# A change to a kernel

A Trainium2 kernel in raw Bass. Each change is traced through the code before it is run; then its result is given, and at the end why.

## The inputs

The reference program's inputs, by name, type and shape:

~~~text
L0_attn_hidden: float32 [4, 1024, 256]
L0_attn_Wq: float32 [256, 256]
L0_attn_Wk: float32 [256, 256]
L0_attn_Wv: float32 [256, 256]
L0_attn_Wo: float32 [256, 256]
L0_ffn_gate_w: float32 [8, 256]
L0_ffn_lb_bias: float32 [8]
L0_ffn_expert_gate_w: float32 [8, 128, 256]
L0_ffn_expert_up_w: float32 [8, 128, 256]
L0_ffn_expert_down_w: float32 [8, 256, 128]
L0_ffn_shared_gate_w: float32 [256, 256]
L0_ffn_shared_up_w: float32 [256, 256]
L0_ffn_shared_down_w: float32 [256, 256]
~~~

## The kernel

This version passes the check below. Parts that the changes do not touch are left out, as marked.

~~~python
from contextlib import ExitStack
import concourse.bass as bass
from concourse import mybir
F32 = mybir.dt.float32
I32 = mybir.dt.int32
BF16 = mybir.dt.bfloat16
ALU = mybir.AluOpType
ACT = mybir.ActivationFunctionType
AX = mybir.AxisListType
P = 128
D = 256
KT = D // P
H, HD = 16, 16
WIN = 64
GT = 256
TPG = GT // P
BPG = GT // WIN
HPT = P // HD
QH = HPT // 2
E = 8
# ... lines 21 to 34 left out
def layer(nc, x, wqkvo, wgate, bias, wffn, identity, consts, out):
    T = x.shape[0]
    NT = T // P
    NG = T // GT
    GPB = 1024 // GT
    XC = 8
# ... lines 41 to 47 stand in the diff
        def sb(name, shape, dt=F32):
            return ctx.enter_context(nc.sbuf_tensor(name, shape, dt))
        def sem(name):
            return ctx.enter_context(nc.semaphore(name))
        xs = sb("xs", [P, NT, D])
        y = sb("y", [P, TPG, D])
        yT = sb("yT", [P, KT, GT])
        wA = sb("wA", [P, 4, KT, D])
        wF = sb("wF", [P, E + NS, 6 * P])
# ... lines 57 to 81 left out
        onesf = sb("onesf", [P, P])
        logits = sb("logits", [P, NT, E])
        biasb = sb("biasb", [P, E])
        cst = sb("cst", [P, NCONST])
        before = sb("before", [P, P], BF16)
        onesb = sb("onesb", [P, P], BF16)
# ... lines 88 to 91 left out
        sel = sb("sel", [P, NT, E], BF16)
        seen = sb("seen", [P, E], BF16)
        picked = sb("picked", [P, K + 1, TPG, E])
        slots = sb("slots", [P, TPG, E])
        slot = sb("slot", [P, GPB, K, TPG], I32)
        fill = sb("fill", [P, ZR])
        fill_at = sb("fill_at", [P, E], I32)
        counts = sb("counts", [P, 4, E])
# ... lines 100 to 105 stand in the diff
        ps = ctx.enter_context(nc.psum_tensor("ps", [P, 8, 512], F32))
# ... lines 107 to 115 stand in the diff
            for c in range(0, n * K * TPG * D, K * TPG * D)]
        NY = len(ya)
        zin = z[:, :, :, :].rearrange("p g t c -> p (g t) c")
        table = [probs[:, i, 0:NTS * E].rearrange("p (t e) -> p t e", e=E) for i in range(2)]
        esc = probs[:, 0, 640:640 + NT * E].rearrange("p (t e) -> p t e", e=E)
        token_sum = probs[:, 0, 896:896 + NT]
        wsum = probs[:, 1, 640:640 + E]
        few = probs[:, 1, 704:704 + E * NT].rearrange("p (e k) -> p e k", e=E)
# ... lines 124 to 129 stand in the diff
        s_x = [sem(f"x_loaded_{i}") for i in range(XC)]
        s_x0 = sem("first_x_loaded")
        s_w2 = sem("weights_vo_loaded")
        s_masks, s_bd2 = sem("masks_ready"), sem("first_q_by_other_heads")
# ... lines 134 to 151 left out
        s_nm, s_nh, s_nl = sem("neg_max"), sem("neg_max_hi"), sem("neg_max_lo")
# ... lines 153 to 159 left out
        s_lgp, s_lg = sem("logits_in_psum"), sem("logits_ready")
        s_tok = sem("tokens_numbered")
        s_pl = sem("places_step")
        s_rk, s_cum, s_sl, s_ix, s_sc = (sem("ranking_step"), sem("places_in_psum"), sem("places_copied"),
                                         sem("slots_ready"), [sem(f"rows_scattered_{i}") for i in range(GPB)])
        s_cnt, s_fo, s_fill, s_tab, s_tw = (sem("counts_in_psum"), sem("fill_places"), sem("tiles_filled"),
                                            sem("tile_table"), sem("tile_weights"))
# ... lines 167 to 173 left out
        s_esc = sem("router_scores")
        s_rt, s_cs, s_tot = sem("routing_step"), sem("column_sums"), sem("totals_in_psum")
        s_gu, s_sg = sem("gate_up_in_psum"), sem("silu_ready")
        s_hf = sem("hidden_ready")
        s_yd, s_acc, s_out = sem("ffn_out_in_psum"), sem("rows_accumulated"), sem("out_stored")
# ... lines 179 to 185 left out
        def after(eng, s, value):
            if not isinstance(value, int) or value > 0:
                eng.wait_ge(s, value)
        def weights_at(w):
            return (w + E) % NW
        def sweep(eng, step, prologue, epilogue):
            prologue()
            for g in range(NG):
                step(g, g // GPB, g % GPB, g % 2, min(g, 3), min(NG - 1 - g, 2))
            epilogue()
        def sweep_tiles(eng, tile, begin=None):
# ... lines 197 to 206 left out
        with nc.Block() as block:
            @block.sync
            def _(eng):
# ... lines 210 to 225 left out
                def load_weights(w):
                    eng.dma_start(wF[:, weights_at(w), :], wffn[:, weights_at(w), :]).then_inc(s_wf, 16)
# ... lines 228 to 234 left out
                def step(g, turn, place, par, old, ahead):
                    for n in range(BPG):
                        if ahead or n < BPG - 1:
                            load_mrow(BPG * g + n + 1, (n + 1) % 2)
                        if n == 1 and 4 <= g < NW + 2:
                            load_weights(g - 2)
                def prologue():
                    eng.wait_ge(s_pad, 1)
                    load_mrow(0, 0)
                def epilogue():
                    pass
# ... lines 246 to 253 stand in the diff
                for c in range(GPB):
                    eng.wait_ge(s_sc[c], 64 * NG // GPB)
                eng.wait_ge(s_tab, 1)
                row_regs = [eng.alloc_register(f"row_{m}") for m in range(8)]
                def rows_of(q):
                    eng.load(row_regs, tile_row[0:1, bass.ds(8 * q, 8)])
                def load_rows(q8, m8, first, last):
                    t, q, m = later(q8, m8, 0)
                    row = eng.snap(row_regs[m8], min_val=0, max_val=E * REGION)
                    after(eng, s_T, t - 7)
                    after(eng, s_ds, t - 7)
                    eng.dma_start(zin[:, m, :], z_slots[bass.ds(row, P), :]).then_inc(s_zin[m], 16)
# ... lines 266 to 271 left out
                for m in range(8):
                    eng.wait_ge(s_ysc[m], 16 * (NTS // 8))
# ... lines 274 to 282 left out
            def _(eng):
                count = [0]
                def chain(ins):
                    count[0] += 1
                    ins.then_inc(s_pool, 1)
                    eng.wait_ge(s_pool, count[0])
# ... lines 289 to 309 left out
                eng.memset(onesb[:, :], 1.0).then_inc(s_masks, 1)
# ... lines 311 to 313 left out
                chain(eng.tensor_copy(before[:, :], const("before")))
# ... lines 315 to 317 left out
                eng.memset(seen[:, :], 0.0).then_inc(s_setup, 1)
                eng.wait_ge(s_setup, 1)
                def places(G, c):
                    eng.wait_ge(s_rk, 7 * (G + 1))
                    eng.tensor_tensor(picked[:, K, :, :], chosen[:, G % 2, 0, :, :],
                                      const("expert").unsqueeze(1).to_broadcast([P, TPG, E]), ALU.mult).then_inc(s_pl, 1)
                    eng.wait_ge(s_sl, G + 1)
                    eng.tensor_tensor(picked[:, 0:K, :, :], slots[:, :, :].unsqueeze(1).to_broadcast([P, K, TPG, E]),
                                      chosen[:, G % 2, :, :, :], ALU.mult).then_inc(s_pl, 1)
                    eng.tensor_tensor(seen[:, :], seen[:, :], sel[:, TPG * G, :], ALU.add).then_inc(s_pl, 1)
                    eng.wait_ge(s_pl, 8 * G + 3)
                    eng.tensor_tensor(seen[:, :], seen[:, :], sel[:, TPG * G + 1, :], ALU.add).then_inc(s_pl, 1)
                    for n, w in ((5, 4), (6, 2), (7, 1)):
                        eng.tensor_tensor(picked[:, :, :, 0:w], picked[:, :, :, 0:w], picked[:, :, :, w:2 * w],
                                          ALU.add).then_inc(s_pl, 1)
                        eng.wait_ge(s_pl, 8 * G + n)
# ... lines 334 to 340 stand in the diff
                        for j in range(K):
                            eng.indirect_dma_start(z_slots, bass.IndirectOffsetOnAxis(ap=slot[:, c, j, t:t + 1], axis=0),
                                                   z[:, c, t, :], None, bounds_check=E * REGION - 1,
                                                   oob_is_err=False).then_inc(s_sc[c], 16)
                def step(g, turn, place, par, old, ahead):
# ... lines 346 to 352 stand in the diff
                        rstd_of(1, g)
                def prologue():
# ... lines 355 to 364 stand in the diff
                    t, q, m = later(q8, m8, 0)
                    wait_apart(eng, s_y1, t + 1)
                    wait_apart(eng, s_ds, t + 1)
                    eng.indirect_dma_start(y_rows, bass.IndirectOffsetOnAxis(ap=dest[:, m:m + 1], axis=0),
# ... lines 369 to 371 left out
                for g in range(NG):
                    rows = ya[g % NY]
                    eng.wait_ge(s_ya[g % NY], 16 * (g // NY + 1))
                    eng.tensor_tensor(rows[:, 0, :, :], rows[:, 0, :, :], rows[:, 1, :, :], ALU.add).then_inc(s_yy, 1)
            @block.tensor
            def _(eng):
                def bank(n):
                    return ps[:, n, :].rearrange("p (a c) -> p a c", a=2)
                def transposes(src, out_bank, s_done):
                    for k in range(KT):
                        for t in range(TPG):
                            mm = eng.transpose(bank(out_bank)[:, k, t * P:(t + 1) * P],
                                               src[:, t, k * P:(k + 1) * P], identf[:, :])
                    mm.then_inc(s_done, 1)
# ... lines 386 to 388 left out
                def q_of(G, chunks=range(KT), ks=range(KT)):
                    if 0 in chunks and 0 in ks:
                        eng.wait_ge(s_yT, G + 1)
                    for m in chunks:
                        for k in ks:
                            mm = eng.matmul(bank(BANK_A)[:, m, :], wA[:, 0, k, m * P:(m + 1) * P], yT[:, k, :],
# ... lines 395 to 397 left out
                def k_of(G, chunks=range(KT), ks=range(KT), to=BANK_A):
                    if 0 in chunks and 0 in ks and to == BANK_A:
                        eng.wait_ge(s_qs, G + 1)
                    for m in chunks:
                        for k in ks:
                            mm = eng.matmul(bank(to)[:, m, :], wA[:, 1, k, m * P:(m + 1) * P], yT[:, k, :],
# ... lines 404 to 406 left out
                def v_of(G, tiles=range(TPG), ks=range(KT), read=s_k):
                    if 0 in tiles and 0 in ks:
                        eng.wait_ge(read, G + 1)
                    for t in tiles:
                        for k in ks:
                            mm = eng.matmul(bank(BANK_A)[:, t, :], yT[:, k, t * P:(t + 1) * P], wA[:, 2, k, :],
# ... lines 413 to 450 left out
                def pvT_of(b):
                    eng.wait_ge(s_pvc, b + 1)
                    for c in range(KT):
                        mm = eng.transpose(ps[:, PV, (KT + c) * P:(KT + c + 1) * P], pvs[:, c * P:(c + 1) * P],
                                           identf[:, :])
                    mm.then_inc(s_pvT, 1)
                def oT_of(b):
                    eng.wait_ge(s_o, b + 1)
                    eng.transpose(o_T, o[:, :], identf[:, :]).then_inc(s_oTp, 1)
                def wo_of(G, tiles=range(TPG)):
# ... lines 461 to 463 left out
                    for t in tiles:
                        for c in range(2):
                            mm = eng.matmul(bank(BANK_B)[:, t, :], oT[:, c, 2 * t:2 * t + 2, :].rearrange("p b q -> p (b q)"),
# ... lines 467 to 473 left out
                def logits_of(G, tiles=range(TPG)):
                    if 0 in tiles:
                        eng.wait_ge(s_zT, G + 1)
                    for t in tiles:
                        for k in range(KT):
                            mm = eng.matmul(ps[:, BANK_B, E * t:E * (t + 1)], zT[:, G, k, t * P:(t + 1) * P],
                                            wG[:, k, :], start=k == 0, stop=k == KT - 1)
                    if TPG - 1 in tiles:
                        mm.then_inc(s_lgp, 1)
                def places_of(G):
                    eng.wait_ge(s_rk, 7 * (G + 1))
                    after(eng, s_ix, G)
                    one = [sel[:, bass.ds(TPG * G + t, 1), :].rearrange("p o e -> p (o e)") for t in range(TPG)]
                    out = [ps[:, RT, 256 + E * t:256 + E * (t + 1)] for t in range(TPG)]
                    eng.matmul(out[0], before[:, :], one[0], start=True, stop=False)
                    eng.matmul(out[0], onesb[:, :], seen[:, :], start=False, stop=True)
                    eng.matmul(out[1], before[:, :], one[1], start=True, stop=False)
                    eng.matmul(out[1], onesb[:, :], one[0], start=False, stop=False)
                    eng.matmul(out[1], onesb[:, :], seen[:, :], start=False, stop=True).then_inc(s_cum, 1)
                def step(g, turn, place, par, old, ahead):
                    for n in range(BPG):
# ... lines 495 to 507 left out
                        if old or n:
                            pv_of(b - 1, 1 - par if n == 0 else par, (n - 1) % BPG, old or n > 1)
                        project = (q_of, k_of, v_of)[n] if ahead and n < BPG - 1 else None
                        if project:
                            project(g + 1, (0,), (0,))
                        shift_of(b, g, n)
                        if n == 1 and not ahead:
# ... lines 515 to 520 stand in the diff
                            maxima_T(b + 1, n2)
                        if project:
                            project(g + 1, (0,), (1,))
                        if n == 3 and ahead and old >= 2:
                            eng.wait_ge(s_x2, TPG * g)
                            logits_of(g - 2, (0,))
# ... lines 527 to 535 left out
                        if n == 1 and not ahead:
                            eng.wait_ge(s_lg, g - 1)
# ... lines 538 to 545 left out
                def prologue():
# ... lines 547 to 563 left out
                    maxima_T(0, None)
                    eng.wait_ge(s_setup, 1)
                def gate_up(i):
# ... lines 567 to 576 stand in the diff
                    g, e = i // NS, i % NS
                    eng.wait_ge(s_hf, i + 1)
# ... lines 579 to 625 stand in the diff
                def weights(e, c0, c1):
                    return wF[:, bass.ds(e, 1), c0:c1].rearrange("p o c -> p (o c)")
                def rows_T(t, q, m):
                    eng.wait_ge(s_zin[m], 16 * (q + 1))
                    after(eng, s_z1, t - 1)
                    for k in range(KT):
                        mm = eng.transpose(ps[:, 4 + m % 2, k * P:(k + 1) * P], zin[:, m, k * P:(k + 1) * P], identf[:, :])
                    mm.then_inc(s_T, 1)
                def tile_gate_up(t, q, m, reg):
# ... lines 635 to 637 left out
                    for k in range(KT):
                        mm = eng.matmul(ps[:, m % 2, 0:2 * P], z1[:, m % 2, k * P:(k + 1) * P],
                                        weights(e, 2 * k * P, 2 * (k + 1) * P), start=k == 0, stop=k == KT - 1)
                    mm.then_inc(s_g1, 1)
                def hidden_T(t, q, m):
# ... lines 643 to 646 left out
                    eng.transpose(ps[:, 6 + m % 2, 0:P], h1[:, m % 2, 1, :], identf[:, :]).then_inc(s_hT, 1)
                def tile_down(t, q, m, reg):
                    e = eng.snap(expert_regs[reg % 8], min_val=0, max_val=E - 1)
                    eng.wait_ge(s_hTc, t + 1)
                    if t < 2:
                        eng.wait_ge(s_acc, GA - 1 + t)
# ... lines 653 to 655 left out
                def tile(q, m, first, last):
# ... lines 657 to 663 left out
                        experts_of(8 * q + 8, 0)
                    hidden_T(*later(q, m, 0))
                    if not (first and m == 0):
# ... lines 667 to 685 stand in the diff
                def flat(ap):
                    return ap.rearrange("p a k c -> p (a k c)")
                def copy_of(dst, src_bank, s_in, s_out, G):
                    eng.wait_ge(s_in, G + 1)
                    eng.copy(dst, ps[:, src_bank, :].rearrange("p (a c) -> p a c", a=2)).then_inc(s_out, 1)
# ... lines 691 to 701 left out
                def q_copy(G):
                    eng.wait_ge(s_qp, G + 1)
                    eng.copy(qs[:, :], ps[:, BANK_A, :]).then_inc(s_qs, 1)
# ... lines 705 to 712 left out
                def k_copy(G, par, at=BANK_A):
                    eng.wait_ge(s_kp, G + 1)
                    eng.copy(kT[:, par, :, 1:BPG + 1, :].rearrange("p k b c -> p k (b c)"),
                             ps[:, at, :].rearrange("p (a c) -> p a c", a=2)).then_inc(s_k, 1)
# ... lines 717 to 730 left out
                def step(g, turn, place, par, old, ahead):
                    for n in range(BPG):
# ... lines 733 to 753 left out
                        if n == 1 and ahead:
                            q_by_heads(g + 1, 1 - par, (3,))
                            eng.wait_ge(s_k, g + 1)
                            eng.copy(kT[:, 1 - par, :, 0, :], kT[:, par, :, BPG, :]).then_inc(s_halo, 1)
                        if n == 2 and ahead:
                            v_copy(g + 1, 1 - par, (1, 2, 3))
                def prologue():
                    copy_of(yT[:, :, :], BANK_A, s_yTp, s_yT, 0)
                    q_copy(0)
                    eng.wait_ge(s_const, 48)
                    k_copy(0, 0, BANK_B)
                    q_by_heads(0, 0, (0, 1), 1)
                    v_copy(0, 0)
# ... lines 767 to 791 stand in the diff
                    eng.activation(h1[:, m % 2, 0, :], ps[:, m % 2, 0:P], ACT.Silu).then_inc(s_s1, 1)
                def hidden_copy(t, q, m):
                    eng.wait_ge(s_hT, t + 1)
                    after(eng, s_d1, t - 1)
                    eng.copy(hT[:, m % 2, :], ps[:, 6 + m % 2, 0:P]).then_inc(s_hTc, 1)
                def scaled(t, q, m):
                    eng.wait_ge(s_d1, t + 1)
                    after(eng, s_ysc[m], 16 * q)
                    eng.activation(yo[:, m, :], ps[:, 2 + m % 2, 0:D], ACT.Copy, scale=tile_w[:, t:t + 1]).then_inc(s_y1, 1)
# ... lines 801 to 813 left out
            def _(eng):
                def statistics(which, G):
                    for t in range(TPG):
                        eng.bn_stats(stats[:, which, t, :], xs[:, bass.ds(TPG * G + t, 1), :].rearrange("p o d -> p (o d)")
                                     ).then_inc(s_bn[which], 1)
                    for t in range(TPG):
                        wait_apart(eng, s_bn[which], TPG * G + t + 1)
                        eng.bn_aggr(mv[:, which, t, :], stats[:, which, t, :]).then_inc(s_st[which], 1)
                def normalise(which, G, c=0):
                    eng.wait_ge(s_rs[which], G + 1)
                    for t in range(TPG):
                        eng.tensor_scalar((y, z[:, c])[which][:, t, 0:D],
                                          xs[:, bass.ds(TPG * G + t, 1), :].rearrange("p o d -> p (o d)"),
                                          mv[:, which, t, 0:1], rstd[:, which, t:t + 1], ALU.subtract, ALU.mult
                                          ).then_inc(s_yz[which], 1)
                    if which == 1:
                        eng.tensor_copy(z[:, c, :, D], cst[:, bass.ds(TPG * G, TPG)]).then_inc(s_tok, 1)
# ... lines 831 to 843 left out
                def o_of(b):
                    eng.wait_ge(s_pvT, b + 1)
                    eng.reciprocal(rden[:, :], pvT[:, :, HD]).then_inc(s_rc, 1)
                    eng.wait_ge(s_rc, b + 1)
                    eng.tensor_tensor(o[:, :].rearrange("p (h d) -> p h d", h=HPT), pvT[:, :, 0:HD],
                                      rden[:, :].unsqueeze(2).to_broadcast([P, HPT, HD]), ALU.mult).then_inc(s_o, 1)
                def residual(G):
                    eng.wait_ge(s_wo, TPG * (G + 1))
                    for t in range(TPG):
                        xt = xs[:, TPG * G + t, :]
                        eng.tensor_tensor(xt, xt, ps[:, BANK_B, t * D:(t + 1) * D], ALU.add).then_inc(s_x2, 1)
                    eng.wait_ge(s_x2, TPG * (G + 1))
                def logits_add(G):
                    eng.wait_ge(s_lgp, G + 1)
                    eng.tensor_tensor(logits[:, TPG * G:TPG * (G + 1), :], ps[:, BANK_B, 0:TPG * E].rearrange("p (t e) -> p t e", e=E),
                                      biasb[:, :].unsqueeze(1).to_broadcast([P, TPG, E]), ALU.add).then_inc(s_lg, 1)
                def link(ins, value):
                    ins.then_inc(s_rk, 1)
                    eng.wait_ge(s_rk, value)
                def comparisons(G):
                    lg = logits[:, bass.ds(TPG * G, TPG), :]
                    other = lg.unsqueeze(2).to_broadcast([P, TPG, E, E])
                    own = lg.unsqueeze(3).to_broadcast([P, TPG, E, E])
                    lower = const("lower").rearrange("p (e f) -> p e f", e=E).unsqueeze(1).to_broadcast([P, TPG, E, E])
                    eng.wait_ge(s_lg, G + 1)
                    eng.tensor_tensor(cmp_gt[:, :, :, :], other, own, ALU.is_gt).then_inc(s_rk, 1)
                    link(eng.tensor_tensor(cmp_eq[:, :, :, :], other, own, ALU.is_equal), 7 * G + 2)
                    link(eng.tensor_tensor(cmp_eq[:, :, :, :], cmp_eq[:, :, :, :], lower, ALU.mult), 7 * G + 3)
                def ranks(G):
                    link(eng.tensor_tensor(cmp_gt[:, :, :, :], cmp_gt[:, :, :, :], cmp_eq[:, :, :, :], ALU.add), 7 * G + 4)
                    link(eng.tensor_reduce(rank[:, :, :], cmp_gt[:, :, :, :], AX.X, ALU.add), 7 * G + 5)
                    after(eng, s_ix, G - 1)
                    eng.tensor_scalar(sel[:, bass.ds(TPG * G, TPG), :], rank[:, :, :], 1.0 * K, None,
                                      ALU.is_lt).then_inc(s_rk, 1)
                    eng.tensor_tensor(chosen[:, G % 2, :, :, :], rank[:, :, :].unsqueeze(1).to_broadcast([P, K, TPG, E]),
                                      const("choice").unsqueeze(2).unsqueeze(3).to_broadcast([P, K, TPG, E]),
                                      ALU.is_equal).then_inc(s_rk, 1)
                def places_copy(G):
                    eng.wait_ge(s_cum, G + 1)
                    after(eng, s_ix, G)
                    eng.tensor_tensor(slots[:, :, :], ps[:, RT, 256:256 + TPG * E].rearrange("p (t e) -> p t e", e=E),
                                      const("region").unsqueeze(1).to_broadcast([P, TPG, E]), ALU.add).then_inc(s_sl, 1)
                def step(g, turn, place, par, old, ahead):
                    for n in range(BPG):
                        b = BPG * g + n
                        n2 = (n + 1) % BPG
                        if n == 0 and old == 3 and g > 3:
                            places_copy(g - 4)
                        if ahead or n < BPG - 1:
                            maxima(b + 1, n2)
                        if n == 0 and old >= 2:
                            normalise(1, g - 2, (place - 2) % GPB)
                        if ahead or n < BPG - 1:
# ... lines 897 to 902 stand in the diff
                            normalise(0, g + 2)
                        if n == 1 and old == 3:
                            comparisons(g - 3)
                            ranks(g - 3)
                        if n == 2 and not ahead:
                            comparisons(g - 2)
                            ranks(g - 2)
                        if n == 2 and old:
                            residual(g - 1)
                        if n == 3 and g + 3 < NG:
                            for c in range(2, XC) if old == 1 else ():
# ... lines 914 to 920 stand in the diff
                        if n == 3 and ahead and old >= 2:
                            logits_add(g - 2)
                def prologue():
# ... lines 924 to 934 left out
                    for h in range(2, QH):
                        eng.tensor_scalar(bd[:, 0, :, :, h, :], qs[:, :].rearrange("p (m n q) -> p m n q", m=KT, n=BPG),
                                          const("quad")[:, h:h + 1], None, ALU.mult).then_inc(s_bd2, 1)
                    normalise(0, 1)
                    eng.wait_ge(s_pad, 2)
                    maxima(0, 0)
                    neg_max(0, 0)
                    eng.wait_ge(s_x[1], 16)
# ... lines 943 to 983 stand in the diff
                tokens, tiles, tiles_end, mean_w = (counts[:, i, :] for i in range(4))
                def over_tiles(ap):
                    return ap.unsqueeze(1).to_broadcast([P, NTS, E])
# ... lines 987 to 1049 stand in the diff
                    eng.tensor_tensor(h1[:, m % 2, 1, :], h1[:, m % 2, 0, :], ps[:, m % 2, P:2 * P], ALU.mult).then_inc(s_h1, 1)
                def destinations(t, q, m):
                    eng.wait_ge(s_zin[m], 16 * (q + 1))
                    after(eng, s_ysc[m], 16 * q)
                    eng.tensor_scalar(dest[:, m:m + 1], zin[:, m, D + 1:D + 2], tile_e[:, t:t + 1], zin[:, m, D:D + 1],
                                      ALU.not_equal, ALU.add).then_inc(s_ds, 1)
                def tile(q, m, first, last):
                    if not (last and m >= 6):
                        rows_copy(*later(q, m, 2))
# ... lines 1059 to 1066 stand in the diff
                    eng.wait_ge(s_acc, max(g, GA - 1) + 1)
                    eng.tensor_tensor(xs[:, TPG * g:TPG * (g + 1), :], xs[:, TPG * g:TPG * (g + 1), :],
                                      ya[g % NY][:, 0, :, :], ALU.add).then_inc(s_cb, 1)
                for i in range(NG):
                    for e in range(NS):
                        if i < NG - GA:
                            hidden_of(NS * (GA + i) + e)
# ... lines 1074 to 1076 left out
def kernel(**inputs):
# ... lines 1078 to 1096 left out
    T = x.shape[0] * x.shape[1]
# ... lines 1098 to 1130 left out
~~~

## The check

Each version is built for the chip and then run in the instruction-level simulator with its race detector on. The run must end, and the outputs must be finite and agree with the reference within bounds. A version can fail by a data race, a semaphore race, a deadlock, NaN or inf, wrong values, a read of memory that it has not written, or a refusal by the build. The simulator fills memory that was never written with NaN and refuses most reads of bytes that still belong to an earlier tile.

## Change 1, to the kernel above

~~~diff
--- before.py
+++ after.py
@@ -41,7 +41,8 @@
     NS = wffn.shape[1] - E
     NTS = expert_tiles(T)
     REGION = T + P
-    GA = 11
+    GA = 5
+    NU = 3
     NW = E + NS
     at, NCONST = constants(T)
     with ExitStack() as ctx:
@@ -100,6 +101,7 @@
         tile_e, tile_w = sb("tile_e", [P, NTS]), sb("tile_w", [P, NTS])
         tile_ei, tile_row = sb("tile_ei", [P, NTS + 2], I32), sb("tile_row", [P, NTS], I32)
         dest = sb("dest", [P, 8], I32)
+        sg, hf = sb("sg", [P, NU, GT]), sb("hf", [P, NU, GT])
         wAflat = wA[:, :, :, :].rearrange("p w k c -> p (w k c)")
         z1 = wAflat[:, 0:2 * D].rearrange("p (b c) -> p b c", b=2)
         hT = wAflat[:, 512:512 + 2 * P].rearrange("p (b c) -> p b c", b=2)
@@ -107,9 +109,7 @@
         S = [ps[:, 2 * i:2 * i + 2, :] for i in range(2)]
         yo = vm[:, :, :, :, :].rearrange("p a t h d -> p (a t h d)").rearrange("p (b c) -> p b c", b=8)
         vtflat = vt[:, :, :, :, :].rearrange("p a t h d -> p (a t h d)")
-        hf = vtflat[:, 0:NS * GT].rearrange("p (a c) -> p a c", a=NS)
         h1 = vtflat[:, 512:512 + 4 * P].rearrange("p (a b c) -> p a b c", a=2, b=2)
-        sg = y
         ya = [flat[:, c:c + K * TPG * D].rearrange("p (t j d) -> p j t d", j=K, t=TPG) for flat, n in (
             (bd[:, :, :, :, :, :].rearrange("p a m n h q -> p (a m n h q)"), 4),
             (z[:, :, :, :].rearrange("p g t c -> p (g t c)"), 2), (probs[:, :, :].rearrange("p a c -> p (a c)"), 2))
@@ -124,6 +124,7 @@
         def const(name):
             return cst[:, at[name][0]:at[name][0] + at[name][1]]
         PV, RT, BANK_A, BANK_B = 4, 5, 6, 7
+        unit_banks = (0, 1, BANK_A)
         pv = ps[:, PV, 0:2 * KT * WIN].rearrange("p (r q) -> p r q", r=2 * KT)
         pvT = ps[:, PV, 2 * KT * WIN:2 * KT * WIN + KT * P].rearrange("p (h d) -> p h d", h=HPT)
         o_T = ps[:, PV, 0:P]
@@ -246,8 +247,10 @@
                 sweep(eng, step, prologue, epilogue)
                 eng.wait_ge(s_setup, 1)
                 eng.wait_ge(s_fo, 1)
+                fill_regs = [eng.alloc_register(f"fill_{e}") for e in range(E)]
+                eng.load(fill_regs, fill_at[0:1, :])
                 for e in range(E):
-                    row = eng.value_load(fill_at[0:1, e:e + 1], min_val=0, max_val=E * REGION - P)
+                    row = eng.snap(fill_regs[e], min_val=0, max_val=E * REGION - P)
                     eng.dma_start(z_slots[bass.ds(row, P), :], fill[:, :]).then_inc(s_fill, 16)
                 eng.dma_start(z_slots[E * REGION:E * REGION + P, :], fill[:, :]).then_inc(s_fill, 16)
                 eng.wait_ge(s_fill, 16 * (E + 1))
@@ -334,7 +337,6 @@
                     eng.tensor_copy(slot[:, c, :, :], picked[:, 0:K, :, 0]).then_inc(s_ix, 1)
                     eng.tensor_copy(z[:, c, :, D + 1], picked[:, K, :, 0]).then_inc(s_pl, 1)
                 def scatter(G, c):
-                    places(G, c)
                     eng.wait_ge(s_pl, 8 * (G + 1))
                     eng.wait_ge(s_ix, G + 1)
                     for t in range(TPG):
@@ -346,7 +348,10 @@
                     if g and g + 2 < NG:
                         rstd_of(0, g + 3)
                     if g >= GPB:
+                        places(g - GPB, place)
                         scatter(g - GPB, place)
+                    if not ahead:
+                        places(g - 3, (place + 1) % GPB)
                     if old:
                         if g > GPB:
                             eng.wait_ge(s_sc[(g - 1) % GPB], 64 * ((g - 1) // GPB))
@@ -355,10 +360,13 @@
                     rstd_of(0, 3)
                 def epilogue():
                     scatter(NG - 4, 0)
+                    places(NG - 3, 1)
+                    scatter(NG - 3, 1)
                     eng.wait_ge(s_sc[(NG - 1) % GPB], 64 * ((NG - 1) // GPB))
                     rstd_of(1, NG)
-                    scatter(NG - 3, 1)
+                    places(NG - 2, 2)
                     scatter(NG - 2, 2)
+                    places(NG - 1, 3)
                     scatter(NG - 1, 3)
                 sweep(eng, step, prologue, epilogue)
                 def rows_out(q8, m8, first, last):
@@ -515,6 +523,8 @@
                             logits_of(g - 2)
                         if old == 3 and n == (3 if ahead else 2):
                             places_of(g - 3)
+                        if n == 3 and not ahead:
+                            places_of(g - 2)
                         if ahead or n < BPG - 1:
                             if n == 0 and old == 3:
                                 eng.wait_ge(s_sl, g - 3)
@@ -567,10 +577,10 @@
                     g, e = i // NS, i % NS
                     if e == 0:
                         eng.wait_ge(s_zT, g + 1)
-                    after(eng, s_hf, i - 1)
+                    after(eng, s_hf, i - 2)
                     for c in range(2):
                         for k in range(KT):
-                            mm = eng.matmul(bank(e)[:, c, :], wF[:, E + e, (2 * k + c) * P:(2 * k + c + 1) * P],
+                            mm = eng.matmul(bank(unit_banks[i % NU])[:, c, :], wF[:, E + e, (2 * k + c) * P:(2 * k + c + 1) * P],
                                             zT[:, g, k, :], start=k == 0, stop=k == KT - 1)
                     mm.then_inc(s_gu, 1)
                 def down(i):
@@ -579,47 +589,49 @@
                     if e == 0:
                         after(eng, s_acc, g - 1)
                     for t in range(TPG):
-                        mm = eng.matmul(bank(2 + (g + GA) % 2)[:, t, :], hf[:, e, t * P:(t + 1) * P],
+                        mm = eng.matmul(bank(2 + (g + GA) % 2)[:, t, :], hf[:, i % NU, t * P:(t + 1) * P],
                                         wF[:, E + e, 4 * P:6 * P], start=e == 0 and t == 0, stop=e == NS - 1,
                                         skip_group_check=True)
                     mm.then_inc(s_yd, 1)
                 def epilogue():
                     pv_of(BPG * NG - 1, 1, BPG - 1, True)
+                    logits_of(NG - 2)
+                    pvT_of(BPG * NG - 1)
                     eng.wait_ge(s_wf, 16 * NW)
                     gate_up(0)
-                    pvT_of(BPG * NG - 1)
-                    logits_of(NG - 2)
-                    eng.wait_ge(s_nm, BPG * NG)
-                    eng.wait_ge(s_sl, NG - 3)
-                    places_of(NG - 3)
+                    oT_of(BPG * NG - 1)
                     gate_up(1)
-                    oT_of(BPG * NG - 1)
-                    down(0)
                     wo_of(NG - 1)
                     gate_up(2)
+                    places_of(NG - 2)
+                    down(0)
+                    gate_up(3)
                     down(1)
-                    gate_up(3)
                     zT_of(NG - 1, GPB - 1)
+                    gate_up(4)
                     down(2)
-                    places_of(NG - 2)
-                    gate_up(4)
-                    down(3)
                     logits_of(NG - 1)
                     gate_up(5)
+                    down(3)
+                    eng.wait_ge(s_rk, 7 * NG)
+                    eng.wait_ge(s_ix, NG - 1)
+                    for n, column in enumerate((sel[:, NT - 2, :], sel[:, NT - 1, :], seen[:, :])):
+                        mm = eng.matmul(ps[:, RT, 288:288 + E], onesb[:, :], column, start=n == 0, stop=n == 2)
+                    mm.then_inc(s_cnt, 1)
+                    places_of(NG - 1)
+                    gate_up(6)
                     down(4)
-                    gate_up(6)
+                    gate_up(7)
                     down(5)
-                    places_of(NG - 1)
-                    gate_up(7)
-                    eng.wait_ge(s_ix, NG)
-                    eng.matmul(ps[:, RT, 288:288 + E], onesb[:, :], seen[:, :], start=True, stop=True).then_inc(s_cnt, 1)
+                    gate_up(8)
+                    down(6)
+                    gate_up(9)
+                    down(7)
+                    eng.wait_ge(s_cs, 1)
+                    eng.matmul(ps[:, BANK_B, 0:E], onesf[:, :], wsum, start=True, stop=True).then_inc(s_tot, 1)
+                    down(8)
+                    down(9)
                 sweep(eng, step, prologue, epilogue)
-                for i in range(6, NS * GA - 2):
-                    down(i)
-                    gate_up(i + 2)
-                    if i == 13:
-                        eng.wait_ge(s_cs, 1)
-                        eng.matmul(ps[:, BANK_B, 0:E], onesf[:, :], wsum, start=True, stop=True).then_inc(s_tot, 1)
                 expert_regs = [eng.alloc_register(f"expert_{m}") for m in range(8)]
                 def experts_of(first, half):
                     eng.load(expert_regs[4 * half:4 * half + 4], tile_ei[0:1, bass.ds(first, 4)])
@@ -667,19 +679,17 @@
                         tile_down(*later(q, m, -1), m + 7)
                 rows_T(0, 0, 0)
                 rows_T(1, 0, 1)
-                down(NS * GA - 2)
                 experts_of(0, 0)
                 tile_gate_up(0, 0, 0, 0)
-                down(NS * GA - 1)
-                eng.wait_ge(s_hf, NS * GA)
                 sweep_tiles(eng, tile)
                 eng.wait_ge(s_h1, NTS)
                 gate_up(NS * GA)
                 tile_down(NTS - 1, NTS // 8 - 1, 7, 7)
                 eng.wait_ge(s_y1, NTS)
+                gate_up(NS * GA + 1)
                 for i in range(NS * GA, NS * NG):
-                    if i + 1 < NS * NG:
-                        gate_up(i + 1)
+                    if i + 2 < NS * NG:
+                        gate_up(i + 2)
                     down(i)
             @block.scalar
             def _(eng):
@@ -767,25 +777,22 @@
                     copy_of(yT[:, :, :], BANK_A, s_yTp, s_yT, 1)
                 def silu_of(i):
                     eng.wait_ge(s_gu, i + 1)
-                    after(eng, s_hf, i - 1)
-                    eng.activation(sg[:, i % NS, :], ps[:, i % NS, 0:GT], ACT.Silu).then_inc(s_sg, 1)
+                    after(eng, s_hf, i - 2)
+                    eng.activation(sg[:, i % NU, :], ps[:, unit_banks[i % NU], 0:GT], ACT.Silu).then_inc(s_sg, 1)
                 def epilogue():
                     zT_copy(NG - 2)
                     pv_copy(BPG * NG - 1)
-                    silu_of(0)
                     oT_copy(BPG * NG - 1, BPG - 1)
-                    silu_of(1)
-                    silu_of(2)
-                    silu_of(3)
+                    for i in range(4):
+                        silu_of(i)
                     zT_copy(NG - 1)
-                    silu_of(4)
-                    silu_of(5)
+                    for i in range(4, 7):
+                        silu_of(i)
+                    eng.wait_ge(s_lg, NG)
+                    eng.activation(esc, logits[:, :, :], ACT.Sigmoid).then_inc(s_esc, 1)
+                    for i in range(7, NS * GA):
+                        silu_of(i)
                 sweep(eng, step, prologue, epilogue)
-                for i in range(6, NS * GA):
-                    silu_of(i)
-                    if i == 6:
-                        eng.wait_ge(s_lg, NG)
-                        eng.activation(esc, logits[:, :, :], ACT.Sigmoid).then_inc(s_esc, 1)
                 def silu(t, q, m):
                     eng.wait_ge(s_g1, t + 1)
                     after(eng, s_h1, t - 1)
@@ -897,6 +904,8 @@
                             neg_max(b + 1, n2)
                         if n == 1 and not ahead:
                             logits_add(g - 2)
+                        if n == 2 and not ahead:
+                            places_copy(g - 3)
                         if old or n:
                             o_of(b - 1)
                         if n == 0 and ahead == 2:
@@ -914,7 +923,7 @@
                                 eng.wait_ge(s_x[c], 16)
                             statistics(0, g + 3)
                         if n == 3 and not ahead:
-                            places_copy(g - 3)
+                            places_copy(g - 2)
                             normalise(1, g - 1, (place - 1) % GPB)
                         if n == 2 and old:
                             statistics(1, g - 1)
@@ -943,41 +952,15 @@
                     statistics(0, 2)
                 def hidden_of(i):
                     eng.wait_ge(s_sg, i + 1)
-                    after(eng, s_yd, i - 1)
-                    e = i % NS
-                    eng.tensor_tensor(hf[:, e, :], sg[:, e, :], ps[:, e, GT:2 * GT], ALU.mult).then_inc(s_hf, 1)
+                    after(eng, s_yd, i - 2)
+                    u = i % NU
+                    eng.tensor_tensor(hf[:, u, :], sg[:, u, :], ps[:, unit_banks[u], GT:2 * GT], ALU.mult).then_inc(s_hf, 1)
                 def accumulate(g):
                     eng.wait_ge(s_yd, NS * (g + 1))
                     xg = xs[:, TPG * g:TPG * (g + 1), :].rearrange("p t d -> p (t d)")
                     eng.tensor_tensor(xg, xg, ps[:, 2 + (g + GA) % 2, :], ALU.add).then_inc(s_acc, 1)
-                def epilogue():
-                    o_of(BPG * NG - 1)
-                    logits_add(NG - 2)
-                    places_copy(NG - 3)
-                    hidden_of(0)
-                    comparisons(NG - 2)
-                    residual(NG - 1)
-                    statistics(1, NG - 1)
-                    hidden_of(1)
-                    ranks(NG - 2)
-                    hidden_of(2)
-                    normalise(1, NG - 1, 3)
-                    accumulate(0)
-                    places_copy(NG - 2)
-                    hidden_of(3)
-                    hidden_of(4)
-                    accumulate(1)
-                    logits_add(NG - 1)
-                    comparisons(NG - 1)
-                    ranks(NG - 1)
-                    hidden_of(5)
-                    hidden_of(6)
-                    places_copy(NG - 1)
-                    accumulate(2)
-                    hidden_of(7)
-                sweep(eng, step, prologue, epilogue)
                 count = [0]
-                def link(ins):
+                def chain(ins):
                     count[0] += 1
                     ins.then_inc(s_rt, 1)
                     eng.wait_ge(s_rt, count[0])
@@ -987,63 +970,87 @@
                 def count_tiles():
                     eng.wait_ge(s_cnt, 1)
                     eng.wait_ge(s_pv, BPG * NG)
-                    link(eng.tensor_copy(tokens, ps[:, RT, 288:288 + E]))
+                    chain(eng.tensor_copy(tokens, ps[:, RT, 288:288 + E]))
                     eng.tensor_tensor(fill_at[:, :], tokens, const("region"), ALU.add).then_inc(s_fo, 1)
-                    link(eng.tensor_tensor(few, tokens.unsqueeze(2).to_broadcast([P, E, NT]),
+                    chain(eng.tensor_tensor(few, tokens.unsqueeze(2).to_broadcast([P, E, NT]),
                                            const("tile_rows").unsqueeze(1).to_broadcast([P, E, NT]), ALU.is_gt))
-                    link(eng.tensor_reduce(tiles, few, AX.X, ALU.add))
-                    link(eng.tensor_tensor(few[:, :, 0:E], tiles.unsqueeze(1).to_broadcast([P, E, E]),
+                    chain(eng.tensor_reduce(tiles, few, AX.X, ALU.add))
+                    chain(eng.tensor_tensor(few[:, :, 0:E], tiles.unsqueeze(1).to_broadcast([P, E, E]),
                                            const("upto").rearrange("p (e f) -> p e f", e=E), ALU.mult))
-                    link(eng.tensor_reduce(tiles_end, few[:, :, 0:E], AX.X, ALU.add))
+                    chain(eng.tensor_reduce(tiles_end, few[:, :, 0:E], AX.X, ALU.add))
                 def tile_table():
-                    link(eng.tensor_tensor(table[0], const("tile").unsqueeze(2).to_broadcast([P, NTS, E]),
+                    chain(eng.tensor_tensor(table[0], const("tile").unsqueeze(2).to_broadcast([P, NTS, E]),
                                            over_tiles(tiles_end), ALU.is_ge))
-                    link(eng.tensor_reduce(tile_e[:, :], table[0], AX.X, ALU.add))
-                    link(eng.tensor_tensor(table[0], table[0], over_tiles(tiles), ALU.mult))
-                    link(eng.tensor_reduce(tile_w[:, :], table[0], AX.X, ALU.add))
+                    chain(eng.tensor_reduce(tile_e[:, :], table[0], AX.X, ALU.add))
+                    chain(eng.tensor_tensor(table[0], table[0], over_tiles(tiles), ALU.mult))
+                    chain(eng.tensor_reduce(tile_w[:, :], table[0], AX.X, ALU.add))
                 def tile_places():
-                    link(eng.tensor_tensor(tile_w[:, :], const("tile"), tile_w[:, :], ALU.subtract))
-                    link(eng.tensor_scalar(table[0][:, :, 0], tile_e[:, :], 1.0 * REGION, None, ALU.mult))
-                    link(eng.tensor_scalar(tile_w[:, :], tile_w[:, :], 1.0 * P, None, ALU.mult))
-                    link(eng.tensor_tensor(tile_w[:, :], tile_w[:, :], table[0][:, :, 0], ALU.add))
-                    link(eng.memset(tile_ei[:, :], 0))
-                    link(eng.tensor_scalar(tile_ei[:, 0:NTS], tile_e[:, :], 1.0 * (E - 1), None, ALU.min))
-                    link(eng.tensor_scalar(tile_row[:, :], tile_w[:, :], 1.0 * E * REGION, None, ALU.min))
+                    chain(eng.tensor_tensor(tile_w[:, :], const("tile"), tile_w[:, :], ALU.subtract))
+                    chain(eng.tensor_scalar(table[0][:, :, 0], tile_e[:, :], 1.0 * REGION, None, ALU.mult))
+                    chain(eng.tensor_scalar(tile_w[:, :], tile_w[:, :], 1.0 * P, None, ALU.mult))
+                    chain(eng.tensor_tensor(tile_w[:, :], tile_w[:, :], table[0][:, :, 0], ALU.add))
+                    chain(eng.memset(tile_ei[:, :], 0))
+                    chain(eng.tensor_scalar(tile_ei[:, 0:NTS], tile_e[:, :], 1.0 * (E - 1), None, ALU.min))
+                    chain(eng.tensor_scalar(tile_row[:, :], tile_w[:, :], 1.0 * E * REGION, None, ALU.min))
                     eng.memset(h1[:, 0, 0, 0:1], 0.0).then_inc(s_tab, 1)
                 def token_weights():
                     eng.wait_ge(s_esc, 1)
-                    link(eng.tensor_tensor(esc, esc, sel[:, :, :], ALU.mult))
-                    link(eng.tensor_reduce(token_sum, esc, AX.X, ALU.add))
+                    chain(eng.tensor_tensor(esc, esc, sel[:, :, :], ALU.mult))
+                    chain(eng.tensor_reduce(token_sum, esc, AX.X, ALU.add))
                 def weight_sums():
-                    link(eng.tensor_scalar(token_sum, token_sum, 1e-8, None, ALU.add))
-                    link(eng.reciprocal(token_sum, token_sum))
-                    link(eng.tensor_tensor(esc, esc, token_sum.unsqueeze(2).to_broadcast([P, NT, E]), ALU.mult))
+                    chain(eng.tensor_scalar(token_sum, token_sum, 1e-8, None, ALU.add))
+                    chain(eng.reciprocal(token_sum, token_sum))
+                    chain(eng.tensor_tensor(esc, esc, token_sum.unsqueeze(2).to_broadcast([P, NT, E]), ALU.mult))
                     eng.tensor_reduce(wsum, esc.rearrange("p t e -> p e t"), AX.X, ALU.add).then_inc(s_cs, 1)
                 def mean_weights():
                     eng.wait_ge(s_tot, 1)
-                    link(eng.tensor_scalar(mean_w, tokens, 1.0, None, ALU.max))
-                    link(eng.reciprocal(mean_w, mean_w))
-                    link(eng.tensor_tensor(mean_w, mean_w, ps[:, BANK_B, 0:E], ALU.mult))
+                    chain(eng.tensor_scalar(mean_w, tokens, 1.0, None, ALU.max))
+                    chain(eng.reciprocal(mean_w, mean_w))
+                    chain(eng.tensor_tensor(mean_w, mean_w, ps[:, BANK_B, 0:E], ALU.mult))
                 def tile_weights():
-                    link(eng.tensor_tensor(table[1], tile_e[:, :].unsqueeze(2).to_broadcast([P, NTS, E]),
+                    chain(eng.tensor_tensor(table[1], tile_e[:, :].unsqueeze(2).to_broadcast([P, NTS, E]),
                                            over_tiles(const("expert")), ALU.is_equal))
-                    link(eng.tensor_tensor(table[1], table[1], over_tiles(mean_w), ALU.mult))
+                    chain(eng.tensor_tensor(table[1], table[1], over_tiles(mean_w), ALU.mult))
                     eng.tensor_reduce(tile_w[:, :], table[1], AX.X, ALU.add).then_inc(s_tw, 1)
-                between = {8: count_tiles, 9: tile_table, 10: tile_places, 11: token_weights, 12: weight_sums, 14: mean_weights,
-                           15: tile_weights}
+                def epilogue():
+                    o_of(BPG * NG - 1)
+                    logits_add(NG - 2)
+                    comparisons(NG - 2)
+                    ranks(NG - 2)
+                    residual(NG - 1)
+                    statistics(1, NG - 1)
+                    places_copy(NG - 2)
+                    hidden_of(0)
+                    hidden_of(1)
+                    normalise(1, NG - 1, 3)
+                    hidden_of(2)
+                    accumulate(0)
+                    hidden_of(3)
+                    logits_add(NG - 1)
+                    comparisons(NG - 1)
+                    ranks(NG - 1)
+                    hidden_of(4)
+                    places_copy(NG - 1)
+                    count_tiles()
+                    hidden_of(5)
+                    accumulate(1)
+                    tile_table()
+                    hidden_of(6)
+                    tile_places()
+                    accumulate(2)
+                    hidden_of(7)
+                    token_weights()
+                    weight_sums()
+                    hidden_of(8)
+                    accumulate(3)
+                    mean_weights()
+                    hidden_of(9)
+                    tile_weights()
+                sweep(eng, step, prologue, epilogue)
                 def rows_copy(t, q, m):
                     eng.wait_ge(s_T, t + 1)
                     after(eng, s_g1, t - 1)
                     eng.tensor_copy(z1[:, m % 2, :], ps[:, 4 + m % 2, 0:D]).then_inc(s_z1, 1)
-                for i in range(8, NS * GA):
-                    hidden_of(i)
-                    if i == NS * GA - 1:
-                        rows_copy(0, 0, 0)
-                        rows_copy(1, 0, 1)
-                    if i % NS == 1:
-                        accumulate(i // NS - 1)
-                    if i in between:
-                        between[i]()
                 def hidden(t, q, m):
                     eng.wait_ge(s_s1, t + 1)
                     after(eng, s_hT, t - 1)
@@ -1059,8 +1066,10 @@
                     if not (last and m == 7):
                         hidden(*later(q, m, 1))
                     destinations(*later(q, m, 0))
+                rows_copy(0, 0, 0)
+                rows_copy(1, 0, 1)
+                accumulate(GA - 1)
                 hidden(0, 0, 0)
-                accumulate(GA - 1)
                 sweep_tiles(eng, tile)
                 def combined(g):
                     eng.wait_ge(s_yy, g + 1)
~~~

### Trace

1. The hunks in order.
 - Constants: GA 11 to 5, new NU = 3.
 - sg and hf become own tensors [P, 3, 256] F32, 6 KiB per partition together; the aliases on vt and y go.
 - unit_banks = (0, 1, 6).
 - sync: one load of eight fill registers, then snap.
 - gpsimd: places() leaves scatter(); an extra places(g - 3) in the last step; new epilogue order.
 - tensor step: places_of(g - 2) at n == 3 of the last step. gate_up and down use i % NU, and gate_up waits for i - 2. The epilogue is rewritten and the loop to 2·GA is removed. The tail looks two units ahead.
 - scalar: silu_of uses NU; all 2·GA units run in the epilogue.
 - vector: places_copy(g - 3) moves to n == 2, places_copy(g - 2) at n == 3; link renamed chain; new epilogue.

2. Unit count. down runs NS units per group, and epilogue calls gate_up 0..9 and down 0..9. With NS = 2 (old `bank(e)` used banks 0 and 1, and places 2 + parity hold the output), NS·GA = 10. Scalar silu_of covers 0..3, 4..6, 7..9. Vector hidden_of covers 0..9. Every count matches.

3. NU = 3 rotation on the tensor engine. gate_up(i) waits s_hf ≥ i - 2, so hidden_of(i-3), the last reader of bank unit_banks[i%3], is done. silu_of(i) waits s_hf ≥ i - 2, so sg[i%3] was read by hidden_of(i-3). hidden_of(i) waits s_yd ≥ i - 2, so down(i-3) has read hf[i%3]. All three gaps are 3. At i = 3: gate_up(3) waits s_hf ≥ 1. Closed.

4. Does gate_up on bank 6 (unit 2) meet BANK_A's earlier users? BANK_A holds q, k, v projections and yT transposes, whose last group is NG - 1, and its v_copy is waited for in the last step. zT_of is unprinted; zT_copy's source bank is unprinted too. gate_up(2) follows wo_of(NG-1), which waits on attention output long after v_copy. zT_of(NG-1) comes after gate_up(2) and down(1); if its bank were BANK_A it would hit unit 2 or 5. The passing kernel has `bank(e)` only, so this is not decided by old code. The banks of zT_of are left out.

5. Which bank do the old zT transposes for NG - 2 use, and is bank 6 drained before gate_up(2)? zT_copy(NG-2) heads the scalar epilogue before silu_of, and wo_of(NG-1) needs oT_copy(NG-1), issued after zT_copy(NG-2) on the same scalar queue. oT_copy's completion therefore follows zT_copy's, as ScalarE is strict FIFO. Closed for that copy.

6. Banks 0 and 1 at gate_up(0) and gate_up(1). S[i] covers banks 2i and 2i+1. Attention block BPG·NG - 1 has parity 1 and uses banks 2, 3; block before it used banks 0, 1. The probabilities of the last block were awaited by pv_of, so the earlier one's readers are done. gate_up(0) previously sat before pvT_of too. down(0) starts in bank 2 + (0 + 5) % 2 = 3; with GA = 11 it was also 3, so parity is kept. The tail's groups g ≥ 5 in down: `g, e = i // NS`, (g + GA) % 2 continues alternating. Closed.

7. places pipeline on the last step g = NG - 1. Tensor: places_of(NG-4) at n == 2, places_of(NG-3) at n == 3. places_of(G) waits s_rk ≥ 7(G+1) and s_ix ≥ G. For G = NG - 3, ranks(NG-3) ran at vector n == 2, (comparisons(g-2)), so s_rk reaches 7(NG-2). s_ix ≥ NG - 3 needs pool places(NG-4). Vector: places_copy(NG-4) at n == 2, places_copy(NG-3) at n == 3 waits s_cum ≥ NG - 2 and s_ix ≥ NG - 3.

8. Pool step NG - 1: scatter of g - GPB = NG - 5, then places(NG-4), whose place index is (3 + 1) % 4 = 0. It waits s_sl ≥ NG - 3, from places_copy(NG-4) at n == 2. Does vector need something from pool issued after this, before n == 2? The pool step then continues with `if old:` and rstd_of(1, g), needed by normalise(1, g - 1) at n == 3 or normalise(1, g - 2) at n == 0. normalise(1, NG-3) at n == 0 waits s_rs[1] ≥ NG - 2. rstd_of(1, G)'s first lines are unprinted, but epilogue calls rstd_of(1, NG) while step calls rstd_of(1, g): the argument is a count, so step NG - 1 yields s_rs = NG - 1, and step NG - 2 yields NG - 2. normalise at n == 0 is met by the previous step; n == 3 by this one, after n == 2's places_copy. No cycle here.

9. Is tensor held meanwhile? places_of(NG-4) at tensor n == 2 waits s_ix ≥ NG - 4, from places(NG-5) at pool step NG - 1, which needs s_sl ≥ NG - 4, given by vector's places_copy(g - 4) at n == 0. Vector n == 2 then waits s_cum ≥ NG - 3 while tensor n == 2 needs maxima work from vector. On vector at n == 2, maxima(b + 1) and neg_max run before places_copy(g-3); tensor places_of comes before maxima_T(b + 1) in its n == 2. shift_of at n == 2 needs products made at vector n == 1. places_copy precedes o_of(b - 1), but tensor's earlier parts of n == 2 concern o_of of older blocks, issued at vector n == 1. Vector's ranks(NG-4) were at n == 1 of step NG - 1 (old == 3: comparisons(g - 3)), so s_rk is ready. At n == 3, tensor needs s_ix ≥ NG - 3 from places(NG-4), fed by s_sl from n == 2. Closed.

10. PSUM RT columns 256: places_of(NG-3) overwrites what places_copy(NG-4) read; s_ix ≥ NG - 3 follows pool reading slots after s_sl. Other users of RT bank share it (maxima transposes, by the wait `eng.wait_ge(s_sl, g - 3)` before them at n == 0, old == 3). With two engines in one bank×quadrant this wait matters. At step NG - 1, after places_of(NG-4) at n == 2 comes maxima_T(b + 1, 3) writing, while vector's places_copy(NG-4) reads RT. The printed guard covers `if n == 0 and old == 3` only. Formerly places_copy(NG-4) was at n == 3 of the last step, with maxima_T at n == 2 likewise after places_of. In the earlier epilogue `s_nm ≥ BPG·NG` was waited before places_of(NG-3), showing RT is shared with neg_max's reads.

11. Is that s_nm wait still implied? places_of(NG-3) now sits at tensor n == 3, after shift_of(b, g, 3). shift_of uses neg_max parts (s_nh, s_nl), which derive from s_nm's data of block 4·NG - 1. shift_of precedes places_of in the n == 3 body, so the last neg_max is read; only its body is unprinted. After n == 3 no maxima_T follows. For n == 2, places_of(NG-4) is followed by maxima_T(b + 1, 3) and vector's order is maxima, neg_max(b + 1, 3), places_copy(NG-4). neg_max waits for maxima_T, which is after places_of in tensor order, so by the time places_copy runs at n == 2 the maxima_T is already complete. Its place after neg_max closes that pair.

12. Pool epilogue: scatter(NG-4, 0) waits s_pl ≥ 8(NG-3), done in step. places(NG-3) waits s_sl ≥ NG - 2, from vector n == 3. Then rstd_of(1, NG) needs statistics(1, NG-1), issued by vector after ranks(NG-2); vector's places_copy(NG-2) waits s_cum ≥ NG - 1 from places_of(NG-2), which waits s_ix ≥ NG - 2 from places(NG-3). Satisfied. Tensor reaches places_of(NG-2) after wo_of(NG-1) and gate_up(2); gate_up(2) has a nonpositive wait. Closed.

13. Later order. Tensor down(0) waits s_hf ≥ 1; vector hidden_of(0) follows places_copy(NG-2). zT_of(NG-1) needs normalise(1, NG-1), after hidden_of(1); tensor has issued gate_up(3), down(1). hidden_of(2) needs silu(2), gate_up(2). accumulate(0) needs s_yd ≥ 2: down(1). hidden_of(3) needs s_yd ≥ 1. logits_add(NG-1) needs logits_of, after down(2) (s_hf 3). hidden_of(4) needs silu_of(4), which follows zT_copy(NG-1). down(3) is after gate_up(5), whose s_hf ≥ 3. Tensor then waits s_rk ≥ 7NG and s_ix ≥ NG - 1: vector ranks(NG-1) precede hidden_of(4), and pool places(NG-2) needs s_sl only. places_of(NG-1) follows; vector places_copy(NG-1) after hidden_of(4), which needs gate_up(4). gate_up(6) waits s_hf ≥ 4. down(2) starts group 1, waiting s_acc ≥ 0. down(4) waits s_acc ≥ 1. down(6) waits s_acc ≥ 2: accumulate(1) needs s_yd 4. All progress.

14. The count column sums sel of the last two tiles plus seen at s_ix = NG - 1. s_ix's increment comes before seen's completeness? places(G) adds seen, waits s_pl chain (8G + 5..7), then slot copy increments s_ix; so seen through NG - 2 is included, and groups NG - 1's sel tiles are added. Does pool's places(NG-1) overwrite seen meanwhile? It adds after s_sl ≥ NG, from places_copy(NG-1), waiting s_cum of places_of(NG-1), issued after the count matmuls on the in-order tensor queue. Closed. Columns 288..296 lie outside 256..272.

15. Vector count_tiles reads RT after s_cnt, once places_copy is done; no later RT writer except rows_T at `4 + m % 2`, bank 5, whose rows_T(1) must follow count_tiles. It needs s_zin, hence s_tab, hence tile_places. Closed.

16. BANK_B at s_tot: wsum matmul follows down(7) and s_cs. weight_sums follows logits_add(NG-1). The scalar esc sigmoid waits s_lg ≥ NG after silu_of(6); token_weights runs after hidden_of(7), which needs silu_of(7), queued after the sigmoid. Tensor waits s_cs after down(7), s_hf ≥ 8: consistent. fill_at uses probs-free memory; `few`, table[0] on probs need s_pv ≥ BPG·NG, waited. esc in probs[:, 0] is written by scalar after pv_of. Closed.

17. Tiles: tile_gate_up writes banks 0 and 1 (`m % 2`), formerly after down(NS·GA - 2) for the first tile and after down(NS·GA - 1) and s_hf ≥ NS·GA for the later ones. Now down(9) in the epilogue waits s_hf ≥ 10, so unit 9's readers of bank 0 and unit 8's bank 6 are done; silu precedes hidden. Tile transposes in banks 6 and 7 also follow; mean_weights' BANK_B read precedes hidden_of(9), mean reads after s_tot. tile_down waits s_acc ≥ GA - 1 + t: 4, then 5; accumulate(4) precedes sweep. rows_copy(0), rows_copy(1) come before accumulate(4) and need only rows_T.

18. z1 aliases wA[0:512], hT wA[512:768], used after projections; h1 on vt at 512..1023. tile_places' memset writes h1[0,0,0], vt float 512, with s_pv waited. Formerly hf lived at vt 0..511; no conflict now. y is freed.

19. Tail: gate_up(10) is issued before tile_down(NTS - 1): unit 10 uses bank unit_banks[1] = 1, after s_h1 ≥ NTS. Its wait s_hf ≥ 8 holds. gate_up(11) uses bank 6, the last hidden_copy's bank for even m; tile_down waited s_hTc ≥ NTS, s_y1 too. gate_up(12) uses bank 0, free. Unit 12's group 6: down(10) writes bank 2 + (5+5)%2 = 2, s_y1 ≥ NTS drained it. Vector's tail loop `if i < NG - GA` calls hidden_of(NS(GA+i)+e). Scalar's tail for silu is unprinted, and hidden_of(12) order with accumulate is i - 2 consistent. The accumulate calls there are unprinted but per group: down(i) with e == 0 waits s_acc ≥ g - 1, looked at two ahead: gate_up(i+2) waits s_hf ≥ i, and hidden_of(i-1) precedes any accumulate it needs. `combined(g)` waits s_acc ≥ max(g, 4) + 1.

20. Space: sg + hf add 6144 bytes per partition. The total cannot be formed. Registers: fill_regs are eight more on sync beside eight row_regs, in place of value_load's own eight; the budget is not stated and the Trainium skill does not say.

21. fill_at race: sync waits s_fo ≥ 1 before the load. row max E·REGION - P is kept. s_ya buffers alias bd, z and probs; NY unchanged.

22. Weighing: every printed wait closes. The riskiest new access is unit 2's bank 6, closed by wo_of following the scalar queue, though zT_of's bank is unprinted. The forecast is a pass.

Verdict before the run: it passes the check (chance of passing: 66 in 100).

### Result

The version failed with a data race.

~~~text
PsumBankConflict: PSUM bank conflict (core 0): PE WRITE(ps) and the earlier DVE READ(ps) both use PSUM bank 7, partitions 0-31, and nothing orders them: the earlier instruction is DVE instruction #748 and engine PE is only synchronized with DVE instructions through #747.
Prior Instruction I-11262 : DVE TensorTensor wait:S[logits_in_psum]>=15 out=[dt.float32@logits_set+224:[[256, 128], [1, 16]]] in=[dt.float32@ps_set+3584:[[4096, 128], [1, 16]], dt.float32@biasb_set:[[8, 128], [0, 2], [1, 8]]] op=AluOpType.add  update:S[logits_ready]++1
Current Instruction I-5265 :  PE Matmult wait:S[zT_copied]>=15 out=[dt.float32@ps_set+3584:[[4096, 128], [1, 256]]] in=[dt.float32@wA_set+1536:[[2048, 128], [1, 256]], dt.float32@oT_set:[[512, 128], [1, 128]]] start_tensor_calc=True stop_tensor_calc=False tile_size=(128, 128) tile_position=(0, 0) 
~~~

## Trying a fix

DVE instruction #748 waits for `logits_in_psum` 15 and raises `logits_ready`; its output starts at element 224, group 14. It is `logits_add(NG - 2)`, reading bank 7, BANK_B. The PE matmul reads wA and `oT` and writes bank 7: `wo_of(NG - 1)`. Its shown wait, `zT_copied` 15, says nothing of that read. `oT_of(BPG * NG - 1)` waits for `s_o`, which `o_of` raises just before `logits_add`, so PE is ordered only through #747. Before the change `down(0)` stood ahead of `wo_of(NG - 1)`, and its wait for `hidden_of(0)` covered the read. The change moved `down(0)` behind it. A repair can make the tensor engine wait for `s_lg` to reach NG - 1 before `wo_of(NG - 1)`; moving `down(0)` back would undo the new order. The other printed uses of BANK_B in the epilogue have such waits.

~~~diff
--- before.py
+++ after.py
@@ -602,4 +602,5 @@
                     oT_of(BPG * NG - 1)
                     gate_up(1)
+                    eng.wait_ge(s_lg, NG - 1)
                     wo_of(NG - 1)
                     gate_up(2)
~~~

The wait counts fifteen increments, the last from `logits_add(NG - 2)`, so its bank 7 read is complete before the output projection writes. It cannot close a cycle: that vector instruction needs `o_of(BPG * NG - 1)` and `logits_of(NG - 2)`, both fed by tensor work issued earlier. No space or count changes. The remaining risk is a second fault behind this one, in the RT bank order, unit 2's bank 6 or the unprinted tail, so passing is likely but not sure. Chance of passing: 69 in 100.

The patched version passed the check.

The race is gone and the check found no other fault; the patched version was not run on a chip. The patch cures the fault by waiting for the reader's own increment, and it keeps the new order. It only bars `wo_of(NG - 1)` from overlapping that read. That the other `BANK_B` uses are covered rests partly on left-out lines: `s_zT` reaches `residual` through `zT_of`, whose body is unprinted.

## Why change 1 failed

The rule: a TensorE write to a PSUM bank must be ordered after every earlier access by another engine to the same bank and quadrant, by a wait on an increment of that access, of a later compute instruction of its engine or of a drain there, directly or through a chain of other waits. Vector's in-order queue gave `down(0)` that cover before the change; the first two `gate_up` calls have no positive `s_hf` wait to replace it. By the Trainium skill's PSUM page, a PE write and DVE read that overlap in one bank and quadrant raise an error and can return wrong data. `wo_of` also overwrites columns 0 to 15, holding the logits. A chip run could therefore be harmed (not run).

The trace in hindsight. The forecast before the run was wrong. No step visited bank 7 between `logits_of(NG - 2)` and `wo_of(NG - 1)`. Step 5 used `wo_of(NG-1)` only to order bank 6, and step 16 took up `BANK_B` only at `s_tot`. Step 13 noted that "Tensor down(0) waits s_hf ≥ 1" without asking what that wait had guarded in its old place.

The removed lines showed that place, and Vector's old and new epilogues both put `logits_add(NG - 2)` ahead of `hidden_of(0)`. The printed `if n == 1 and not ahead: eng.wait_ge(s_lg, g - 1)` in the tensor step also pointed to a reader that has to finish first.

Step 22's "every printed wait closes" is not refuted by these runs, since the fault is a wait that is missing. Its false sentence is "The riskiest new access is unit 2's bank 6", because the access that failed was `wo_of` on bank 7, and the patched version passed with bank 6 unchanged. Step 19 also muddles "Unit 12's group 6: down(10)": unit 10 belongs to group 5, although the bank it gives, 2, is right. Step 6's "gate_up(0) previously sat before pvT_of too" is wrong in its "too": the new epilogue calls `gate_up(0)` after `pvT_of`. Step 13's "pool places(NG-2) needs s_sl only" is also wrong, because `places` waits for `s_rk` as well; `ranks(NG - 2)` has met that wait by then, so no cycle follows.

To carry over. When instructions on one engine's queue are reordered, take each wait that moves behind a write, list the accesses by other engines that it had ordered before that write, including those covered only through another engine's in-order queue, and check that a wait ahead of the write still covers them.
